# A change to a kernel

A Trainium2 kernel in raw Bass. Each change is traced through the code before it is run; then its result is given, and at the end why.

## The inputs

The reference program's inputs, by name, type and shape:

~~~text
x: float32 [2, 2048, 512]
ctx_1024: float32 [2, 77, 512]
mask_Bx1x1xS2_ff1: float32 [2, 1, 1, 77]
L0_xattn_wq: float32 [512, 512]
L0_xattn_bq: float32 [512]
L0_xattn_wk: float32 [512, 512]
L0_xattn_bk: float32 [512]
L0_xattn_wv: float32 [512, 512]
L0_xattn_bv: float32 [512]
L0_xattn_wo: float32 [512, 512]
L0_xattn_bo: float32 [512]
L0_ffn_w_q: float32 [512, 2048]
L0_ffn_bn_gamma: float32 [2048]
L0_ffn_bn_beta: float32 [2048]
L0_ffn_keys: float32 [8, 128, 2, 128]
L0_ffn_down_embed: float32 [16384, 512]
L0_ffn_up_embed: float32 [16384, 512]
~~~

## The kernel

This version passes the check below. Parts that the changes do not touch are left out, as marked.

~~~python
from contextlib import ExitStack
import concourse.bass as bass
from concourse import mybir
F32 = mybir.dt.float32
BF16 = mybir.dt.bfloat16
U32 = mybir.dt.uint32
ALU = mybir.AluOpType
ACT = mybir.ActivationFunctionType
AX = mybir.AxisListType
P = 128
B, S, D = 2, 2048, 512
SK, H = 77, 16
HD = D // H
NT = B * S // P
TPB = S // P
KC = D // P
G = 4
GK = G * SK
PH, NK, TOP = 8, 128, 8
NM = 2 * PH
QD = NM * P
NPICK = PH * TOP
LN_EPS = 1e-5
BN_EPS = 1e-5
QSCALE = float(HD) ** -0.5
SCORE_HEADS = [(0, 6), (6, 6), (12, 4)]
NCH = -(-H * SK // P)
CH = 3
FIRST_HEAD = [min(c * P // SK, H - CH) for c in range(NCH)]
VW = CH * HD
CHUNK_GROUPS = [range(c, min(c + 4, NCH)) for c in range(0, NCH, 4)]
NG = len(CHUNK_GROUPS)
SLOTS = 32
# ... lines 34 to 36 left out
RING = 4
def xattn_peer(nc, x, ctxT, mask, wq, bq, wk, bk, wv, bv, v_keep, wo, bo,
               w_q, w_qT, gammaT, betaT, keysT, table, x2_dram, out):
    x_v = x.rearrange("b (t p) d -> (b t) p d", p=P)
    out_v = out.rearrange("b (t p) d -> (b t) p d", p=P)
    with ExitStack() as persistent:
        def maker(stack, block=""):
            def sb(name, shape, dt=F32):
                return stack.enter_context(nc.sbuf_tensor(block + name, shape, dt))
            def ps(name, shape, dt=F32):
                return stack.enter_context(nc.psum_tensor(block + name, shape, dt))
            def sem(name):
                return stack.enter_context(nc.semaphore(block + name))
            return sb, ps, sem
        sb, _, sem = maker(persistent)
        amat = sb("amat", [P, KC, QD])
        flat = amat[:, :, :].rearrange("p c n -> p (c n)")
        attn_w = flat.rearrange("p (w c n) -> p w c n", w=4, c=KC)
        v_pack = flat[:, 3 * KC * D:3 * KC * D + B * NCH * VW]\
            .rearrange("p (b c n) -> p b c n", b=B, c=NCH)
        bias_row = sb("bias_row", [P, QD])
        kbd = [place.rearrange("p (g k) -> p g k", g=G)
               for place in (bias_row[:, 0:G * GK], flat[:, 2 * KC * D:2 * KC * D + G * GK])]
        rows = sb("rows", [P, SLOTS, 2 * D])
        place = rows[:, :, :].rearrange("p s n -> p (s n)")
# ... lines 62 to 69 stand in the diff
        mean_var2 = sb("mean_var2", [P, NT, 2])
        rstd2 = sb("rstd2", [P, NT])
        ones = sb("ones", [1, P])
        minus_half = sb("minus_half", [P, NM])
        w_in = sem("w_in")
        with ExitStack() as first_two:
            sb, _, sem = maker(first_two)
            x_t = sb("x_t", [P, 2, D])
            x_in = [sem(f"x_in{i}") for i in range(2)]
            mask_bias = sb("mask_bias", [P, B * SK])
            bo_b = sb("bo_b", [P, D])
            bq_s = sb("bq_s", [P, KC])
            with ExitStack() as own:
# ... lines 83 to 96 stand in the diff
                kbd, v_pack, mask_bias, bo_b, bq_s, ident, ones, minus_half):
    sb, ps, sem = make
    ctx_sb = sb("ctx_sb", [P, KC, B * SK])
    bk_sb = sb("bk_sb", [P, KC])
    bv_b = sb("bv_b", [SK, D])
# ... lines 102 to 104 left out
    k_ps = ps("k_ps", [P, KC, 512])
    v_ps = [ps(f"v_ps{b}", [SK, D]) for b in range(B)]
# ... lines 107 to 109 left out
    ctx_in, wk_in, wv_in, qo_in = sem("ctx_in"), sem("wk_in"), sem("wv_in"), sem("qo_in")
    bk_in, bv_in, small_in = sem("bk_in"), sem("bv_in"), sem("small_in")
    k_made, v_made, packed = sem("k_made"), sem("v_made"), sem("packed")
    ident_zero, ident_made, repeat_made = sem("ident_zero"), sem("ident_made"), sem("repeat_made")
    kbd_zero, kbd_made, v_biased, mask_step = (sem("kbd_zero"), sem("kbd_made"), sem("v_biased"),
                                               sem("mask_step"))
    with nc.Block() as block:
        @block.sync
        def _(sp):
            sp.dma_start(ctx_sb[:, :, :], ctxT.rearrange("(c p) n -> p c n", p=P)).then_inc(ctx_in, 16)
            sp.dma_start(attn_w[:, 2], wk.rearrange("(c p) n -> p c n", p=P)).then_inc(wk_in, 16)
            sp.dma_start(attn_w[:, 3], wv.rearrange("(c p) n -> p c n", p=P)).then_inc(wv_in, 16)
            sp.dma_start(x_t[:, 0, :], x_v[0]).then_inc(x_in[0], 16)
            sp.dma_start(attn_w[:, 0], wq.rearrange("(c p) n -> p c n", p=P)).then_inc(qo_in, 16)
            sp.dma_start(attn_w[:, 1], wo.rearrange("(c p) n -> p c n", p=P)).then_inc(qo_in, 16)
            sp.wait_ge(qo_in, 32)
        @block.scalar
        def _(act):
            act.dma_start(bk_sb[:, :], bk).then_inc(bk_in, 16)
            act.dma_start(bv_b[:, :], bv.partition_broadcast(SK)).then_inc(bv_in, 16)
            act.dma_start(bq_s[:, :], bq).then_inc(small_in, 16)
            act.dma_start(mask_bias[:, :], mask.partition_broadcast(P)).then_inc(small_in, 16)
            act.dma_start(keep_sb[:, :, :], v_keep).then_inc(small_in, 16)
            act.dma_start(bo_b[:, :], bo.partition_broadcast(P)).then_inc(small_in, 16)
        @block.gpsimd
        def _(pool):
            pool.memset(ident[:, :], 0.0).then_inc(ident_zero, 1)
            pool.memset(minus_half[:, :], -0.5)
            pool.memset(ones[:, :], 1.0)
            pool.wait_ge(ident_zero, 1)
            pool.affine_select(out=ident[:, :], in_=ident[:, :], compare_op=ALU.not_equal, fill=1.0,
                               base=0, pattern=[[-1, P]], channel_multiplier=1)\
                .then_inc(ident_made, 1)
            pool.memset(kbd[0], 0.0).then_inc(kbd_zero, 1)
            pool.wait_ge(k_made, KC)
            pool.memset(kbd[1], 0.0).then_inc(kbd_zero, 1)
        @block.tensor
        def _(pe):
# ... lines 148 to 163 left out
            for i in range(B * NCH):
                b, c = divmod(i, NCH)
                first = c * P % SK
# ... lines 167 to 169 left out
                mm = pe.matmul(pack_ps[:, bank, at:at + VW], tokens[:, first:first + P],
                               v_sb[:, b, head0:head0 + VW], start=True, stop=True)
                if at == (chunks_a_bank - 1) * VW:
                    mm.then_inc(packed, 1)
        @block.vector
        def _(dve):
# ... lines 176 to 181 left out
            for b in range(B):
                dve.wait_ge(kbd_zero, b + 1)
                for r in range(G):
                    head = slice(r * HD, (r + 1) * HD)
                    ins = dve.tensor_tensor(
                        kbd[b][head, :, r * SK:(r + 1) * SK], k_ps[head, :, b * SK:(b + 1) * SK],
                        bk_sb[head, :].unsqueeze(2).to_broadcast([HD, KC, SK]), ALU.add)
            ins.then_inc(kbd_made, 1)
            dve.wait_ge(bv_in, 16)
            for b in range(B):
                dve.wait_ge(v_made, b + 1)
                dve.tensor_tensor(v_sb[:, b, :], v_ps[b][:, :], bv_b[:, :], ALU.add)\
                   .then_inc(v_biased, 1)
            dve.wait_ge(small_in, 64)
            dve.tensor_scalar(bq_s[:, :], bq_s[:, :], QSCALE, None, ALU.mult)
            dve.tensor_scalar(mask_bias[:, :], mask_bias[:, :], -1.0, 1.0, ALU.mult, ALU.add)\
               .then_inc(mask_step, 1)
            dve.wait_ge(mask_step, 1)
            dve.tensor_scalar(mask_bias[:, :], mask_bias[:, :], -1e9, None, ALU.mult)
            for bank in range(KC):
                b, part = divmod(bank, KC // B)
                first = part * chunks_a_bank
                dve.wait_ge(packed, bank + 1)
                some = slice(first, first + chunks_a_bank)
                dve.tensor_tensor(v_pack[:, b, some, :],
# ... lines 207 to 213 stand in the diff
    xn_t = sb("xn_t", [P, D])
    xnT = sb("xnT", [P, KC, P])
    qT = sb("qT", [P, KC, P])
    zeros = sb("zeros", [1, D], BF16)
    prob_pad = sb("prob_pad", [P, 2, NCH * P])
# ... lines 219 to 224 left out
    mean_var = sb("mean_var", [P, 2, 2])
    rstd = sb("rstd", [P, 2, 1])
    var_eps = sb("var_eps", [P, 1])
    var_eps2 = sb("var_eps2", [P, 1])
    mean_var2_t = sb("mean_var2_t", [P, 2])
# ... lines 230 to 267 stand in the diff
            def load_x(t, par):
                wait(sp, "xn_done", t - 1)
                sp.dma_start(x_t[:, par, :], x_v[t]).then_inc(x_in[par], 16)
            def step(s, par, half, has, batch):
                if 1 in has:
                    load_x(s + 1, 1 - par)
                if -3 in has:
                    wait(sp, "x2_done", s - 2)
                    sp.dma_start(x2_dram[s - 3], x2_all[:, bass.ts(s - 3, D)])\
                      .then_inc(x2_out[1 - par], 16)
                if -1 in has:
                    sp.dma_start(xr_t[:, 1 - par, :], x_v[s - 1]).then_inc(xr_in[1 - par], 16)
                if isinstance(s, int) and s < KC:
                    sp.dma_start(wq2[:, s, :], w_q[s * P:(s + 1) * P, :]).then_inc(w_in, 16)
                    some = slice(s * NM // KC, (s + 1) * NM // KC)
                    sp.dma_start(wq2T[:, some, :],
                                 w_qT.rearrange("(m p) n -> p m n", p=P)[:, some, :])\
                      .then_inc(w_in, 16)
            pipeline(sp, step)
            for par in range(2):
                sp.wait_ge(x2_out[par], 16 * (NT // 2))
        @block.gpsimd
        def _(pool):
            def first_rstd(t, par):
                wait(pool, "stats_eps", t + 1)
                pool.tensor_tensor(rstd[:, par, :], var_eps[:, :], minus_half[:, 0:1], ALU.pow)\
                    .then_inc(ev["rstd_done"], 1)
            def step(s, par, half, has, batch):
                if -3 in has:
                    wait(pool, "stats2_eps", s - 2)
                    pool.tensor_tensor(rstd2[:, bass.ds(s - 3, 1)], var_eps2[:, :],
                                       minus_half[:, 0:1], ALU.pow).then_inc(ev["rstd2_done"], 1)
                if 1 in has:
                    first_rstd(s + 1, 1 - par)
                if -1 in has:
# ... lines 303 to 310 stand in the diff
                dve.wait_ge(x_in[par], (half + 1) * 16)
                carry(dve)
                dve.bn_stats(stats[:, :], x_t[:, par, :]).then_inc(ev["stats_done"], 1)
                wait(dve, "stats_done", t + 1)
                carry(dve)
# ... lines 316 to 318 left out
                dve.tensor_scalar(var_eps[:, :], mean_var[:, par, 1:2], LN_EPS, None, ALU.add)\
                   .then_inc(ev["stats_eps"], 1)
            def norm_x(t, par):
                wait(dve, "rstd_done", t + 1)
                wait(dve, "xn_turned", t)
                dve.tensor_scalar(xn_t[:, :], x_t[:, par, :], mean_var[:, par, 0:1],
                                  rstd[:, par, :], ALU.subtract, ALU.mult)\
                   .then_inc(ev["xn_done"], 1)
            def shift_scores(m, par, batch):
# ... lines 328 to 330 left out
                for i, (h0, n) in enumerate(SCORE_HEADS):
                    ins = dve.tensor_tensor(
# ... lines 333 to 335 left out
                ins.then_inc(ev["masked"], 1)
                wait(dve, "masked", m + 1)
                dve.tensor_reduce(smax[:, :], prob[:, par], AX.X, ALU.max).then_inc(ev["max_done"], 1)
                wait(dve, "max_done", m + 1)
                dve.tensor_tensor(prob[:, par], prob[:, par],
                                  smax[:, :].unsqueeze(2).to_broadcast([P, H, SK]),
                                  ALU.subtract).then_inc(ev["shifted"], 1)
            def residual(b, par):
                wait(dve, "wo_done", b + 1)
                wait(dve, "xr_bias", b + 1)
                x2 = x2_all[:, bass.ts(b, D)]
                dve.tensor_tensor(x2, att_ps[:, :], xr_t[:, par, :], ALU.add).then_inc(ev["x2_done"], 1)
# ... lines 348 to 377 left out
            def step(s, par, half, has, batch):
                if -1 in has:
                    shift_scores(s - 1, 1 - par, batch(-1))
                if -3 in has:
                    residual(s - 3, 1 - par)
                if 1 in has:
                    first_stats(s + 1, 1 - par, half + par)
                if -1 in has:
                    sum_exp(s - 1, 1 - par)
                if -2 in has:
                    norm_attention(s - 2, par)
                if 0 in has:
                    scale_q(s)
                if 1 in has:
                    norm_x(s + 1, 1 - par)
# ... lines 393 to 399 left out
        def _(act):
            def copy_probT(b, r):
                wait(act, "probT_turned", b * NG + r + 1)
                wait(act, "att_part", (b - 1) * NG + r + 1)
                n = len(CHUNK_GROUPS[r]) * P
                act.activation(probT[:, r, 0:n], probT_ps[:, r % 2, 0:n], ACT.Copy)\
                   .then_inc(ev["probT_done"], 1)
            def step(s, par, half, has, batch):
                b = s - 2
                if 0 in has:
                    wait(act, "xn_turned", s + 1)
                    wait(act, "q_done", s)
                    act.activation(xnT[:, :, :], turn_ps[:, :, :], ACT.Copy).then_inc(ev["xnT_done"], 1)
                if -1 in has:
                    wait(act, "shifted", s)
                    act.activation(prob[:, 1 - par], prob[:, 1 - par], ACT.Exp)\
                       .then_inc(ev["exp_done"], 1)
                if -2 in has:
                    for r in range(1, NG):
                        copy_probT(b, r)
                    wait(act, "att_turned", b + 1)
                    wait(act, "wo_done", b)
                    act.activation(attT[:, :, :], turn_ps[:, :, :], ACT.Copy).then_inc(ev["attT_done"], 1)
                if -1 in has:
                    copy_probT(s - 1, 0)
            pipeline(act, step)
        @block.tensor
        def _(pe):
# ... lines 428 to 433 left out
            def output(b):
                wait(pe, "attT_done", b + 1)
                for c in range(KC):
                    mm = pe.matmul(att_ps[:, :], attT[:, c, :], attn_w[:, 1, c, :],
                                   start=(c == 0), stop=(c == KC - 1))
                mm.then_inc(ev["wo_done"], 1)
            def turn_prob(b, par, r):
# ... lines 441 to 443 left out
                for i, c in enumerate(CHUNK_GROUPS[r]):
                    mm = pe.transpose(probT_ps[:, r % 2, i * P:(i + 1) * P],
                                      prob_pad[:, par, c * P:(c + 1) * P], ident[:, :])
                mm.then_inc(ev["probT_turned"], 1)
            def values(b, r, batch):
                if r == 0:
                    if isinstance(b, int) and b == 0:
                        wait(pe, "zeros_made", 1)
                    wait(pe, "x2_done", b)
                    pe.matmul(att_ps[:, :], zeros[:, 0:P], zeros[:, :], start=True, stop=False)
                wait(pe, "probT_done", b * NG + r + 1)
                for i, c in enumerate(CHUNK_GROUPS[r]):
                    head0 = FIRST_HEAD[c] * HD
                    mm = pe.matmul(att_ps[:, head0:head0 + VW], probT[:, r, i * P:(i + 1) * P],
                                   v_pack[:, batch, c, :],
                                   start=False, stop=(c == NCH - 1))
                mm.then_inc(ev["att_part"], 1)
            def project(t, j):
                if j == 0:
                    wait(pe, "xnT_done", t + 1)
                    wait(pe, "qT_done", t)
                for c in range(KC):
                    mm = pe.matmul(q_ps[:, j, :], attn_w[:, 0, c, j * P:(j + 1) * P],
                                   xnT[:, c, :], start=(c == 0), stop=(c == KC - 1))
                if j == KC - 1:
                    mm.then_inc(ev["q_done"], 1)
            def turn_attention(b):
                wait(pe, "att_normed", b + 1)
                for c in range(KC):
                    mm = pe.transpose(turn_ps[:, c, :], att[:, c * P:(c + 1) * P], ident[:, :])
                mm.then_inc(ev["att_turned"], 1)
            def score(t, batch):
                wait(pe, "qT_done", t + 1)
                wait(pe, "masked", t)
                for i, (h0, n) in enumerate(SCORE_HEADS):
                    h = h0
                    while h < h0 + n:
                        g, stop = h // G, min(h0 + n, (h // G + 1) * G)
                        mm = pe.matmul(score_ps[:, i, (h - h0) * SK:(stop - h0) * SK], qT[:, g, :],
                                       kbd[batch][:, g, (h - g * G) * SK:(stop - g * G) * SK],
# ... lines 484 to 490 stand in the diff
                if -3 in has:
                    output(s - 3)
                if now:
                    project(s, 0)
                if back2:
                    turn_prob(s - 2, par, 1)
                if now:
                    project(s, 1)
                if back2:
                    values(s - 2, 0, batch(-2))
                    turn_prob(s - 2, par, 2)
                if now:
                    project(s, 2)
                if back2:
                    values(s - 2, 1, batch(-2))
# ... lines 506 to 603 stand in the diff
    X2_RING = 4
    NQ = NM // 4
    gamma = sb("gamma", [P, NM])
    beta = sb("beta", [P, NM])
    var = sb("var", [P, NM])
    mean_q = sb("mean_q", [P, NM])
    rs = sb("rs", [P, NM])
    scale = sb("scale", [P, NM])
    offset = sb("offset", [P, NM])
    more_rows = sb("more_rows", [P, HALF, 2 * D])
    keys_sb = more_rows[:, :, :].rearrange("p s n -> p (s n)")[:, 0:QD]
    def four(n):
        g = n % GROUPS
        return more_rows if g == GROUPS - 1 else rows[:, g * HALF:(g + 1) * HALF, :]
# ... lines 618 to 620 left out
    keys_scaled, offset_wide = xnT[:, 1, 0:2], xnT[:, 1, 2:4]
# ... lines 622 to 633 left out
    expo = sb("expo", [P, PH, TOP])
    esum = sb("esum", [P, PH])
    idx = sb("idx", [P, 2, NPICK], U32)
    prob = sb("prob", [P, 2, NPICK])
# ... lines 638 to 650 stand in the diff
    y_out = [sem(f"y_out{i}") for i in range(2)]
    keys_in = sem("keys_in")
    issued = sem("issued")
# ... lines 654 to 660 stand in the diff
    def ring(t, par, half):
        return (half % 2) * 2 + par
    def run(step):
        for t in range(NT):
            step(t, t % 2, t // 2, min(3, NT - 1 - t), t == 0)
    with nc.Block() as block:
        @block.sync
        def _(sp):
            sp.dma_start(gamma[:, :], gammaT).then_inc(keys_in, 16)
            sp.dma_start(beta[:, :], betaT).then_inc(keys_in, 16)
            sp.dma_start(keys_sb[:, :], keysT).then_inc(keys_in, 16)
            def load(t, par, half):
                sp.dma_start(x2_t[:, bass.ts(ring(t, par, half), D)], x2_dram[t])\
                  .then_inc(x2_in[par], 16)
            def store(t, par, half):
# ... lines 676 to 685 left out
            with sp.Fori(0, NT // 2 - 2) as half:
                for par in range(2):
# ... lines 688 to 692 left out
                    sp.wait_ge(y_out[par], (half + 1) * 16)
# ... lines 694 to 700 left out
        def _(pool):
            pool.iota(iota_u[:, :], pattern=[[1, TOP]], base=0, channel_multiplier=0)\
                .then_inc(ev["consts"], 1)
            for q in range(NM // 4):
                some = slice(4 * q, 4 * q + 4)
                wait(pool, "var_eps", q + 1)
                pool.tensor_tensor(rs[:, some], var[:, some], minus_half[:, some], ALU.pow)\
                    .then_inc(ev["rs_done"], 1)
            for n in range(NT * HALVES):
                t, j = divmod(n, HALVES)
                if j % (HALVES // 2) == 0:
                    wait(pool, "idx_done", t * 2 + j // (HALVES // 2) + 1)
                if n >= GROUPS:
                    wait(pool, "up_done", n + 1 - GROUPS)
                if n == 6:
                    wait(pool, "amat_done", NM)
                pool.sem_inc(issued, 1)
                for k in range(HALF):
                    at = j * HALF + k
                    pool.indirect_dma_start(
                        four(n)[:, k, :], None, table[:, :],
                        bass.IndirectOffsetOnAxis(ap=idx[:, t % 2, at:at + 1], axis=0))\
                        .then_inc(row_in[n % GROUPS], 16)
        @block.vector
        def _(dve):
            def fold(q):
                some = slice(4 * q, 4 * q + 4)
                wait(dve, "rs_done", q + 1)
                dve.wait_ge(keys_in, 48)
                dve.tensor_tensor(scale[:, some], rs[:, some], gamma[:, some], ALU.mult)\
                   .then_inc(ev["scale_made"], 1)
                wait(dve, "scale_made", q + 1)
                wait(dve, "mean_done", 4 * q + 4)
                dve.tensor_tensor(offset[:, some], mean_q[:, some], scale[:, some], ALU.mult)\
                   .then_inc(ev["offset_made"], 1)
                wait(dve, "offset_made", q + 1)
                dve.tensor_tensor(offset[:, some], beta[:, some], offset[:, some], ALU.subtract)\
                   .then_inc(ev["offset_done"], 1)
            def norm_queries(q):
                wait(dve, "raw_done", q + 1)
                wait(dve, "scored", q - 1)
                wait(dve, "offset_done", q + 1)
                for i in range(4):
                    m = 4 * q + i
                    at = slice((q % 2 * 4 + i) * P, (q % 2 * 4 + i + 1) * P)
# ... lines 746 to 753 stand in the diff
                    dve.tensor_tensor_reduce(junk, y_ps[:, m % 2, :], wq2T[:, m, :], 1.0,
# ... lines 755 to 766 stand in the diff
                        fold(m // 4 - 1)
            def normed_into(out, t, par, half):
                return dve.tensor_scalar(
                    out, x2_t[:, bass.ts(ring(t, par, half), D)],
                    mean_var2[:, bass.ds(t, 1), 0:1].rearrange("p a b -> p (a b)"),
                    rstd2[:, bass.ds(t, 1)], ALU.subtract, ALU.mult)
            def norm(t, par, half):
                dve.wait_ge(x2_in[par], (half + 1) * 16)
                wait(dve, "turned", t)
                normed_into(xn[:, :], t, par, half).then_inc(ev["xn_done"], 1)
            def norm_again(t, par, half):
                return normed_into(xn_ps[:, par, :], t, par, half)
            HH = PH // 2
            def top_values(q):
                for i in range(4):
                    m = 4 * q + i
                    ins = dve.max(top_s[:, m * TOP:(m + 1) * TOP],
                                  score_ps[:, q % 2, i * NK:(i + 1) * NK])
                return ins
            def top_places(q):
                for i in range(4):
                    m = 4 * q + i
                    h = m // 2
                    ins = dve.max_index(top_i[:, h // HH, m % 2, h % HH, :],
# ... lines 791 to 800 left out
            def pair_best(d):
                for i in range(HH):
                    ins = dve.max(best[:, d * HH + i, :], flat_sums[:, i, :])
                return ins
            def pair_places(d):
                for i in range(HH):
                    h = d * HH + i
                    ins = dve.max_index(best_i[:, h * TOP:(h + 1) * TOP], best[:, h, :],
# ... lines 809 to 1002 left out
        def _(act):
            def turned(t, par):
                wait(act, "turned", t + 1)
                wait(act, "scored", (t - 1) * NQ)
                act.activation(xnT[:, par], turn_ps[:, :, :], ACT.Copy).then_inc(ev["xnT_done"], 1)
# ... lines 1008 to 1012 left out
            def sums_of_products(t, j):
                for k in range(HALF):
                    down = four(t * HALVES + j)[:, k, 0:D]
                    ins = act.activation(down, down, ACT.Copy, accum_out=hid[:, j % RING, k:k + 1])
                ins.then_inc(ev["summed"], 1)
            def step(t, par, half, more, first):
                for j in range(HALVES):
                    if first and j == 0:
                        wait(act, "multiplied", 1)
                    else:
                        wait(act, "coef_done", t * HALVES + j)
                    sums_of_products(t, j)
                    wait(act, "summed", t * HALVES + j + 1)
                    act.activation(act_h[:, j % RING, :], hid[:, j % RING, :], ACT.Gelu_apprx_tanh)\
                       .then_inc(ev["gelu_done"], 1)
                    if j in (1, 8, 10) and more >= 2:
                        seed((1, 8, 10).index(j) + 1)
                    if j == 15 and more >= 3:
                        seed(0)
# ... lines 1032 to 1037 stand in the diff
                wait(act, "a_done", m - 1)
                act.activation(keys_scaled[:, m % 2, :], keys_sb[:, m * P:(m + 1) * P], ACT.Copy,
                               scale=scale[:, m:m + 1]).then_inc(ev["scaled"], 1)
            def widen_offset(m):
                wait(act, "offset_done", m // 4 + 1)
                wait(act, "bias_done", m - 1)
                act.activation(offset_wide[:, m % 2, :], ident[:, :], ACT.Identity, scale=0.0,
                               bias=offset[:, m:m + 1]).then_inc(ev["offset_wide"], 1)
# ... lines 1046 to 1050 left out
            for m in range(NM):
                wait(act, "a_done", m + 1)
                act.activation(amat[:, :, m * P:(m + 1) * P],
                               y_ps[:, m % 2, :].rearrange("p (c n) -> p c n", c=KC), ACT.Copy)\
                   .then_inc(ev["amat_done"], 1)
                if m % 4 == 3:
                    q = m // 4
                    wait(act, "bias_done", m + 1)
                    act.activation(bias_row[:, q * 512:(q + 1) * 512], bias_ps[:, :], ACT.Copy)\
                       .then_inc(ev["bias_kept"], 1)
# ... lines 1061 to 1066 left out
            wait(act, "bias_kept", NQ)
            wait(act, "flagged", 2)
# ... lines 1069 to 1074 left out
            act.activation(ident_ps, ident[:, :], ACT.Copy).then_inc(ev["ident_kept"], 1)
            run(step)
        @block.tensor
        def _(pe):
            def queries_times_cov():
                pe.wait_ge(w_in, 32 * KC)
# ... lines 1081 to 1086 stand in the diff
                    mm.then_inc(ev["yw_done"], 1)
            def raw_queries(q):
                wait(pe, "xnT_done", 1)
                wait(pe, "normed", 4 * (q - 1))
                for i in range(4):
                    m = 4 * q + i
                    for c in range(KC):
                        mm = pe.matmul(q_ps[:, q % 2, i * P:(i + 1) * P],
                                       wq2[:, c, m * P:(m + 1) * P], xnT[:, 0, c, :],
                                       start=(c == 0), stop=(c == KC - 1))
                mm.then_inc(ev["raw_done"], 1)
            def first_scores(q):
                pe.wait_ge(keys_in, 48)
                wait(pe, "topped", q - 1)
                for i in range(4):
# ... lines 1102 to 1104 left out
                    mm = pe.matmul(score_ps[:, q % 2, i * P:(i + 1) * P], q_norm[:, at],
                                   keys_sb[:, m * P:(m + 1) * P], start=True, stop=True)
                mm.then_inc(ev["scored"], 1)
            def score_matrix(m):
                wait(pe, "offset_wide", m + 1)
                if m % 4 == 0:
                    wait(pe, "bias_kept", m // 4)
                mm = pe.matmul(bias_ps[:, (m % 4) * P:(m % 4 + 1) * P], offset_wide[:, m % 2, :],
                               keys_sb[:, m * P:(m + 1) * P], start=True, stop=True)
                mm.then_inc(ev["bias_done"], 1)
                wait(pe, "scaled", m + 1)
                wait(pe, "var_done", min(NM, NM - 1 + m))
                wait(pe, "amat_done", m - 1)
                for c in range(KC):
                    mm = pe.matmul(y_ps[:, m % 2, c * P:(c + 1) * P],
                                   wq2T[:, m, c * P:(c + 1) * P],
                                   keys_scaled[:, m % 2, :], start=True, stop=True)
                mm.then_inc(ev["a_done"], 1)
            def turn(t):
                wait(pe, "xn_done", t + 1)
                wait(pe, "xnT_done", t)
                for c in range(KC):
                    mm = pe.transpose(turn_ps[:, c, :], xn[:, c * P:(c + 1) * P], ident[:, :])
                mm.then_inc(ev["turned"], 1)
            def flag(q):
                wait(pe, "topped", q + 3)
                pe.matmul(score_ps[:, q, :], ident[:, :], amat[:, 0, 0:512], start=True, stop=True)\
                  .then_inc(ev["flagged"], 1)
            def score(t, par, q, c):
# ... lines 1134 to 1137 left out
                mm = pe.matmul(score_ps[:, q % 2, :], xnT[:, par, c, :],
                               amat[:, c, q * 512:(q + 1) * 512], start=False, stop=(c == KC - 1),
                               skip_group_check=True)
                if c == KC - 1:
                    mm.then_inc(ev["scored"], 1)
            def step(t, par, half, more, first):
                chunk_at = {0: 0, 2: 1, 8: 2, 11: 3}
                for j in range(HALVES):
                    if j == 14 and more >= 3:
                        turn(t + 3)
                    if more >= 2:
                        for c in range(2):
                            if j in chunk_at:
                                score(t + 2, par, chunk_at[j], c)
                            if j - 1 in chunk_at:
                                score(t + 2, par, chunk_at[j - 1], 2 + c)
                    if j == 0:
                        wait(pe, "y_done", t - 1)
                    wait(pe, "diag_done", t * HALVES + j + 1)
                    for k in range(HALF):
                        mm = pe.matmul(out_ps[:, par, :], diag[:, j % RING, k, :],
                                       four(t * HALVES + j)[:, k, D:2 * D],
                                       start=(j == 0 and k == 0),
# ... lines 1161 to 1166 stand in the diff
                if q > 0:
                    first_scores(q - 1)
            first_scores(NQ - 1)
            for m in range(NM):
                score_matrix(m)
            wait(pe, "amat_done", NM)
# ... lines 1173 to 1179 left out
            run(step)
def chunk_columns(np):
    keep = np.zeros((P, NCH, VW), np.float32)
    for c, first in enumerate(FIRST_HEAD):
# ... lines 1184 to 1187 left out
def kernel(x, ctx_1024, mask_Bx1x1xS2_ff1, L0_xattn_wq, L0_xattn_bq, L0_xattn_wk, L0_xattn_bk,
# ... lines 1189 to 1197 left out
    w_q = by_head(a["L0_ffn_w_q"])
# ... lines 1199 to 1218 left out
    x2_dram = nc.dram_tensor("x2_dram", (NT, P, D), F32, kind="Internal").ap()
# ... lines 1220 to 1223 left out
~~~

## The check

Each version is built for the chip and then run in the instruction-level simulator with its race detector on. The run must end, and the outputs must be finite and agree with the reference within bounds. A version can fail by a data race, a semaphore race, a deadlock, NaN or inf, wrong values, a read of memory that it has not written, or a refusal by the build. The simulator fills memory that was never written with NaN and refuses most reads of bytes that still belong to an earlier tile.

## Change 1, to the kernel above

~~~diff
--- before.py
+++ after.py
@@ -62,8 +62,10 @@
         x2_all = place[:, 0:NT * D]
         wq2 = place[:, NT * D:NT * D + KC * QD].rearrange("p (c n) -> p c n", c=KC)
         wq2T = place[:, NT * D + KC * QD:NT * D + 2 * KC * QD].rearrange("p (m n) -> p m n", m=NM)
-        cov = place[:, 0:KC * D].rearrange("p (c n) -> p c n", c=KC)
-        mu_row = place[:, KC * D:(KC + 1) * D]
+        cov = amat[:, :, QD - D:QD]
+        mu_row = bias_row[:, QD - D:QD]
+        xsum = bias_row[:, G * GK:G * GK + D]
+        inv_tokens = bias_row[:, G * GK + D:G * GK + D + P]
         junk = place[:, (KC + 1) * D:(KC + 2) * D]
         q_norm = place[:, (KC + 2) * D:(KC + 4) * D]
         ident = sb("ident", [P, P])
@@ -83,14 +85,14 @@
                 setup_block(nc, maker(own, "setup_"), ctxT, mask, wq, bq, wk, bk, wv, bv, v_keep, wo,
                             bo, x_v, x_t, x_in, attn_w, kbd, v_pack, mask_bias, bo_b, bq_s, ident,
                             ones, minus_half)
+            _, ps, _ = maker(persistent)
+            banks = ps("banks", [P, 8, 512])
             with ExitStack() as own:
-                attention_block(nc, maker(own, "attention_"), x_v, x_t, x_in, x2_dram, w_q, w_qT, attn_w, kbd,
+                attention_block(nc, maker(own, "attention_"), banks, xsum, inv_tokens, x_v, x_t, x_in, x2_dram, w_q, w_qT, attn_w, kbd,
                                 v_pack, mask_bias, bo_b, bq_s, ident, minus_half, x2_all,
                                 mean_var2, rstd2, wq2, wq2T, w_in)
         with ExitStack() as own:
-            norm_block(nc, maker(own, "norm_"), x2_all, mean_var2, rstd2, cov, mu_row)
-        with ExitStack() as own:
-            expert_block(nc, maker(own, "expert_"), table, x2_dram, out_v, keysT, gammaT, betaT,
+            expert_block(nc, maker(own, "expert_"), banks, table, x2_dram, out_v, keysT, gammaT, betaT,
                          rows, wq2, wq2T, cov, mu_row, junk, q_norm, amat, bias_row, ones,
                          ident, minus_half, mean_var2, rstd2, w_in)
 def setup_block(nc, make, ctxT, mask, wq, bq, wk, bk, wv, bv, v_keep, wo, bo, x_v, x_t, x_in, attn_w,
@@ -207,7 +209,7 @@
                                   pack_ps[:, bank, 0:chunks_a_bank * VW]
                                   .rearrange("p (c n) -> p c n", n=VW),
                                   keep_sb[:, some, :], ALU.mult)
-def attention_block(nc, make, x_v, x_t, x_in, x2_dram, w_q, w_qT, attn_w, kbd, v_pack, mask_bias, bo_b, bq_s,
+def attention_block(nc, make, banks, xsum, inv_tokens, x_v, x_t, x_in, x2_dram, w_q, w_qT, attn_w, kbd, v_pack, mask_bias, bo_b, bq_s,
                     ident, minus_half, x2_all, mean_var2, rstd2, wq2, wq2T, w_in):
     sb, ps, sem = make
     xr_t = sb("xr_t", [P, 2, D])
@@ -230,38 +232,38 @@
     smax = sb("smax", [P, H])
     ssum = sb("ssum", [P, H])
     rsum = sb("rsum", [P, 2, H])
-    score_ps = ps("score_ps", [P, len(SCORE_HEADS), 512])
-    probT_ps = ps("probT_ps", [P, 2, 512])
-    turn_ps = ps("turn_ps", [P, KC, P])
-    q_ps = ps("q_ps", [P, KC, P])
-    att_ps = ps("att_ps", [P, D])
+    score_ps = banks[:, 0:len(SCORE_HEADS), :]
+    q_ps = banks[:, 3, :].rearrange("p (c n) -> p c n", c=KC)
+    probT_ps = banks[:, 4:6, :]
+    turn_ps = banks[:, 6, :].rearrange("p (c n) -> p c n", c=KC)
+    att_ps = banks[:, 7, :]
     xr_in = [sem(f"xr_in{i}") for i in range(2)]
     x2_out = [sem(f"x2_out{i}") for i in range(2)]
     names = """stats_done stats_aggr stats_eps rstd_done xn_done xn_turned xnT_done q_done qT_done
         score_done masked max_done shifted exp_done sum_done rsum_done probT_turned probT_done
         att_part att_normed att_turned attT_done wo_done xr_bias x2_done stats2_done stats2_aggr
-        stats2_eps rstd2_done mean_var2_kept zeros_made tick""".split()
+        stats2_eps rstd2_done mean_var2_kept zeros_made xn2_done xsum_done sums_ready tick""".split()
     ev = {n: sem(n) for n in names}
     def wait(eng, name, count):
         if not isinstance(count, int) or count > 0:
             eng.wait_ge(ev[name], count)
     def carry(eng):
         eng.sem_inc(ev["tick"], 1)
+    def straight(steps, step):
+        for s in steps:
+            has = {i for i in range(-4, 2) if 0 <= s + i < NT}
+            step(s, s % 2, s // 2, has, lambda i, s=s: (s + i) // TPB)
     def pipeline(eng, step):
-        def straight(steps):
-            for s in steps:
-                has = {i for i in range(-3, 2) if 0 <= s + i < NT}
-                step(s, s % 2, s // 2, has, lambda i, s=s: (s + i) // TPB)
         after = 0
         for batch in range(B):
             first = batch * TPB // 2 + (2 if batch == 0 else 1)
             end = (batch + 1) * TPB // 2 - (0 if batch + 1 < B else 1)
-            straight(range(after, 2 * first))
+            straight(range(after, 2 * first), step)
             with eng.Fori(first, end) as half:
                 for par in range(2):
-                    step(half * 2 + par, par, half, set(range(-3, 2)), lambda i, batch=batch: batch)
+                    step(half * 2 + par, par, half, set(range(-4, 2)), lambda i, batch=batch: batch)
             after = 2 * end
-        straight(range(after, NT + 3))
+        straight(range(after, NT + 3), step)
     with nc.Block() as block:
         @block.sync
         def _(sp):
@@ -303,8 +305,24 @@
                     pool.wait_ge(xr_in[1 - par], (half + par) * 16)
                     pool.tensor_tensor(xr_t[:, 1 - par, :], xr_t[:, 1 - par, :], bo_b[:, :],
                                        ALU.add).then_inc(ev["xr_bias"], 1)
+                if -4 in has:
+                    norm_x2(s - 4, par, half - 2)
+            def norm_x2(t, par, half):
+                x2 = x2_all[:, bass.ts(t, D)]
+                wait(pool, "rstd2_done", t + 1)
+                wait(pool, "mean_var2_kept", t + 1)
+                pool.wait_ge(x2_out[par], (half + 1) * 16)
+                pool.tensor_scalar(x2, x2, mean_var2[:, bass.ds(t, 1), 0:1].rearrange("p a b -> p (a b)"),
+                                   rstd2[:, bass.ds(t, 1)], ALU.subtract, ALU.mult)\
+                    .then_inc(ev["xn2_done"], 1)
+                wait(pool, "xn2_done", t + 1)
+                wait(pool, "xsum_done", t)
+                pool.tensor_tensor(xsum, xsum, x2, ALU.add).then_inc(ev["xsum_done"], 1)
+            pool.memset(xsum, 0.0)
+            pool.memset(inv_tokens, 1.0 / (NT * P)).then_inc(ev["sums_ready"], 1)
+            wait(pool, "sums_ready", 1)
             first_rstd(0, 0)
-            pipeline(pool, step)
+            straight(range(NT + 4), step)
         @block.vector
         def _(dve):
             def first_stats(t, par, half):
@@ -484,7 +502,20 @@
                                        start=True, stop=True)
                         h = stop
                 mm.then_inc(ev["score_done"], 1)
+            moments_left = list(range(NT))
+            def second_moments(tiles, first=False):
+                if first:
+                    wait(pe, "masked", NT)
+                    wait(pe, "qT_done", NT)
+                for _ in range(tiles):
+                    t = moments_left.pop(0)
+                    wait(pe, "xn2_done", t + 1)
+                    x2 = x2_all[:, bass.ts(t, D)]
+                    for j in range(KC):
+                        pe.matmul(banks[:, j, j * P:D], x2[:, j * P:(j + 1) * P], x2[:, j * P:D],
+                                  start=(t == 0), stop=(t == NT - 1))
             def step(s, par, half, has, batch):
+                draining = isinstance(s, int) and s >= NT
                 now, back2 = 0 in has, -2 in has
                 if now:
                     turn_x(s)
@@ -506,98 +537,23 @@
                     values(s - 2, 2, batch(-2))
                 if now:
                     project(s, 3)
+                if draining and s < NT + 2:
+                    second_moments(2, first=(s == NT))
                 if back2:
                     turn_attention(s - 2)
+                if draining and s < NT + 2:
+                    second_moments(2)
                 if -1 in has:
                     turn_prob(s - 1, 1 - par, 0)
                 if now:
                     score(s, batch(0))
             pipeline(pe, step)
-def norm_block(nc, make, x2_all, mean_var2, rstd2, cov, mu_row):
-    sb, ps, sem = make
-    xn2_t = sb("xn2_t", [P, 2, D])
-    xsum = sb("xsum", [P, D])
-    inv_tokens = sb("inv_tokens", [P, P])
-    shift = sb("shift", [P, KC, D])
-    mu = sb("mu", [P, KC])
-    neg_mu = sb("neg_mu", [P, KC])
-    cov_ps = ps("cov_ps", [P, KC, D])
-    mu_row_ps = ps("mu_row_ps", [P, D])
-    mu_ps = ps("mu_ps", [P, KC])
-    ev = {n: sem(n) for n in """xn2_made cov_part xsum_done consts mu_done mu_copied neg_mu_done
-        shift_done cov_made pool_chain""".split()}
-    def wait(eng, name, count):
-        if not isinstance(count, int) or count > 0:
-            eng.wait_ge(ev[name], count)
-    def tiles(eng, step):
-        step(0, 0, True, False)
-        step(1, 1, False, False)
-        with eng.Fori(1, NT // 2 - 1) as half:
-            for par in range(2):
-                step(half * 2 + par, par, False, False)
-        step(NT - 2, 0, False, False)
-        step(NT - 1, 1, False, True)
-    with nc.Block() as block:
-        @block.gpsimd
-        def _(pool):
-            pool.memset(xsum[:, :], 0.0).then_inc(ev["pool_chain"], 1)
-            pool.memset(inv_tokens[:, :], 1.0 / (NT * P)).then_inc(ev["consts"], 1)
-            wait(pool, "pool_chain", 1)
-            def step(t, par, first, final):
-                wait(pool, "xn2_made", t + 1)
-                wait(pool, "xsum_done", t)
-                pool.tensor_tensor(xsum[:, :], xsum[:, :], xn2_t[:, par, :], ALU.add)\
-                    .then_inc(ev["xsum_done"], 1)
-            tiles(pool, step)
-        @block.tensor
-        def _(pe):
-            def step(t, par, first, final):
-                wait(pe, "xn2_made", t + 1)
-                for j in range(KC):
-                    mm = pe.matmul(cov_ps[:, j, j * P:D], xn2_t[:, par, j * P:(j + 1) * P],
-                                   xn2_t[:, par, j * P:D], start=first, stop=final)
-                mm.then_inc(ev["cov_part"], 1)
-            tiles(pe, step)
+            second_moments(len(moments_left) - 1)
+            wait(pe, "x2_done", NT)
             wait(pe, "xsum_done", NT)
-            wait(pe, "consts", 1)
-            pe.matmul(mu_row_ps[:, :], inv_tokens[:, :], xsum[:, :], start=True, stop=True)
-            for c in range(KC):
-                mm = pe.matmul(mu_ps[:, c:c + 1], xsum[:, c * P:(c + 1) * P], inv_tokens[:, 0:1],
-                               start=True, stop=True)
-            mm.then_inc(ev["mu_done"], 1)
-        @block.scalar
-        def _(act):
-            wait(act, "neg_mu_done", 1)
-            for j in range(KC):
-                act.activation(shift[:, j, j * P:D], mu_row_ps[:, j * P:D], ACT.Copy,
-                               scale=neg_mu[:, j:j + 1]).then_inc(ev["shift_done"], 1)
-            act.activation(mu_row, mu_row_ps[:, :], ACT.Copy)
-        @block.vector
-        def _(dve):
-            def step(t, par, first, final):
-                wait(dve, "cov_part", t - 1)
-                wait(dve, "xsum_done", t - 1)
-                dve.tensor_scalar(xn2_t[:, par, :], x2_all[:, bass.ts(t, D)],
-                                  mean_var2[:, bass.ds(t, 1), 0:1].rearrange("p a b -> p (a b)"),
-                                  rstd2[:, bass.ds(t, 1)], ALU.subtract, ALU.mult)\
-                   .then_inc(ev["xn2_made"], 1)
-            tiles(dve, step)
-            wait(dve, "mu_done", 1)
-            dve.tensor_copy(mu[:, :], mu_ps[:, :]).then_inc(ev["mu_copied"], 1)
-            wait(dve, "mu_copied", 1)
-            dve.tensor_scalar(neg_mu[:, :], mu[:, :], -1.0, None, ALU.mult)\
-               .then_inc(ev["neg_mu_done"], 1)
-            wait(dve, "cov_part", NT)
-            for j in range(KC):
-                wait(dve, "shift_done", j + 1)
-                dve.scalar_tensor_tensor(out=cov[:, j, j * P:D], in0=cov_ps[:, j, j * P:D],
-                                         scalar=1.0 / (NT * P), in1=shift[:, j, j * P:D],
-                                         op0=ALU.mult, op1=ALU.add).then_inc(ev["cov_made"], 1)
-            for j in range(KC - 1):
-                wait(dve, "cov_made", j + 1)
-                dve.tensor_scalar(cov[:, j, (j + 1) * P:D], cov[:, j, (j + 1) * P:D], 2.0, None,
-                                  ALU.mult)
-def expert_block(nc, make, table, x2_dram, out_v, keysT, gammaT, betaT, rows, wq2, wq2T, cov,
+            pe.matmul(att_ps, inv_tokens, xsum, start=True, stop=True)
+            second_moments(1)
+def expert_block(nc, make, banks, table, x2_dram, out_v, keysT, gammaT, betaT, rows, wq2, wq2T, cov,
                  mu_row, junk, q_norm, amat, bias_row, ones, ident, minus_half, mean_var2, rstd2,
                  w_in):
     sb, ps, sem = make
@@ -638,13 +594,13 @@
     hid = sb("hid", [P, RING, HALF])
     act_h = sb("act_h", [P, RING, HALF])
     coef = sb("coef", [P, RING, HALF])
-    score_ps = ps("score_ps", [P, 2, 512])
-    turn_ps = ps("turn_ps", [P, KC, P])
-    xn_ps = ps("xn_ps", [P, 2, D])
-    out_ps = ps("out_ps", [P, 2, D])
+    score_ps = banks[:, 0:2, :]
+    turn_ps = banks[:, 2, :].rearrange("p (c n) -> p c n", c=KC)
+    bias_ps = banks[:, 3, :]
+    out_ps = banks[:, 4:6, :]
+    xn_ps = banks[:, 6:8, :]
     y_ps = out_ps
     q_ps = xn_ps
-    bias_ps = ps("bias_ps", [P, 512])
     ident_ps = bias_ps[:, 0:P]
     row_in = [sem(f"row_in{i}") for i in range(GROUPS)]
     x2_in = [sem(f"x2_in{i}") for i in range(2)]
@@ -654,7 +610,8 @@
     ev = {n: sem(n) for n in """xn_done turned xnT_done scored seeded topped early_done shifted
         exp_done idx_done multiplied summed ident_kept gelu_done coef_done diag_done up_done y_done consts yw_done var_done
         mean_done var_eps rs_done scale_made offset_made offset_done raw_done normed scaled bias_done
-        bias_kept a_done amat_done flagged offset_wide""".split()}
+        bias_kept a_done amat_done flagged offset_wide cov_kept act_kept mu_kept
+        squared""".split()}
     def wait(eng, name, count):
         if not isinstance(count, int) or count > 0:
             eng.wait_ge(ev[name], count)
@@ -746,8 +703,16 @@
                     dve.tensor_scalar(q_norm[:, at], q_ps[:, q % 2, i * P:(i + 1) * P],
                                       scale[:, m:m + 1], offset[:, m:m + 1], ALU.mult, ALU.add)\
                        .then_inc(ev["normed"], 1)
+            def keep_moments(j):
+                own, beside = slice(j * P, (j + 1) * P), slice((j + 1) * P, D)
+                dve.tensor_scalar(cov[:, j, own], banks[:, j, own], 1.0 / (NT * P), None, ALU.mult)
+                dve.tensor_scalar(cov[:, j, beside], banks[:, j, beside], 2.0 / (NT * P), None, ALU.mult)\
+                   .then_inc(ev["cov_kept"], 1)
             def query_moments():
+                keep_moments(1)
+                keep_moments(2)
                 dve.wait_ge(w_in, 32 * KC)
+                wait(dve, "mu_kept", 1)
                 for m in range(NM):
                     wait(dve, "yw_done", m + 1)
                     wait(dve, "mean_done", m)
@@ -755,12 +720,18 @@
                                              0.0, ALU.mult, ALU.add, var[:, m:m + 1])\
                        .then_inc(ev["var_done"], 1)
                     wait(dve, "var_done", m + 1)
-                    if m % 4 == 3:
-                        dve.tensor_scalar(var[:, m - 3:m + 1], var[:, m - 3:m + 1], BN_EPS, None,
-                                          ALU.add).then_inc(ev["var_eps"], 1)
                     dve.tensor_tensor_reduce(junk, mu_row, wq2T[:, m, :], 1.0, 0.0,
                                              ALU.mult, ALU.add, mean_q[:, m:m + 1])\
                        .then_inc(ev["mean_done"], 1)
+                    if m % 4 == 3:
+                        some = slice(m - 3, m + 1)
+                        wait(dve, "mean_done", m + 1)
+                        dve.tensor_tensor(scale[:, some], mean_q[:, some], mean_q[:, some], ALU.mult)\
+                           .then_inc(ev["squared"], 1)
+                        wait(dve, "squared", m // 4 + 1)
+                        dve.scalar_tensor_tensor(out=var[:, some], in0=var[:, some], scalar=BN_EPS,
+                                                 in1=scale[:, some], op0=ALU.add, op1=ALU.subtract)\
+                           .then_inc(ev["var_eps"], 1)
                     if m == 1:
                         norm(0, 0, 0)
                     if m % 4 == 1 and m > 4:
@@ -1032,6 +1003,16 @@
                         turned(t + 3, 1 - par)
                     if j == 7 and more >= 1:
                         exponents()
+            def keep_moments(j):
+                own, beside = slice(j * P, (j + 1) * P), slice((j + 1) * P, D)
+                ins = act.activation(cov[:, j, own], banks[:, j, own], ACT.Copy, scale=1.0 / (NT * P))
+                if j < KC - 1:
+                    ins = act.activation(cov[:, j, beside], banks[:, j, beside], ACT.Copy,
+                                         scale=2.0 / (NT * P))
+                ins.then_inc(ev["act_kept"], 1)
+            keep_moments(0)
+            keep_moments(3)
+            act.activation(mu_row, banks[:, 7, :], ACT.Copy).then_inc(ev["mu_kept"], 1)
             turned(0, 0)
             def scale_keys(m):
                 wait(act, "offset_done", m // 4 + 1)
@@ -1081,6 +1062,11 @@
                 for m in range(NM):
                     wait(pe, "var_done", m - 1)
                     for j in range(KC):
+                        if m == 0:
+                            if j in (0, 3):
+                                wait(pe, "act_kept", 1 + j // 3)
+                            else:
+                                wait(pe, "cov_kept", j)
                         mm = pe.matmul(y_ps[:, m % 2, j * P:D], wq2[:, j, m * P:(m + 1) * P],
                                        cov[:, j, j * P:D], start=(j == 0), stop=(j == KC - 1),
                                        skip_group_check=True)
@@ -1161,6 +1147,7 @@
                                        stop=(j == HALVES - 1 and k == HALF - 1))
                     mm.then_inc(ev["up_done"], 1)
             queries_times_cov()
+            wait(pe, "mu_kept", 1)
             turn(0)
             for q in range(NQ):
                 raw_queries(q)
~~~

### Trace

1. The hunks, in order.
- Layout: `cov` moves to `amat[:, :, QD - D:QD]`, `mu_row` to `bias_row` 1536:2048, `xsum` to `bias_row` 1232:1744, `inv_tokens` to 1744:1872.
- Driver: one persistent PSUM tensor `banks` of 8 banks; `norm_block` is dropped.
- Attention PSUM: scores in banks 0-2, q 3, probT 4-5, turn 6, att 7. New semaphores are `xn2_done`, `xsum_done` and `sums_ready`; `has` now reaches -4.
- Pool: `norm_x2` rewrites `x2_all` in place after waiting on `x2_out`, then adds into `xsum`. Pool is now unrolled over `range(NT + 4)`.
- PE: `second_moments` accumulates in banks 0-3, and the mean goes to bank 7.
- Expert: PSUM views, `keep_moments` on DVE and ACT, variance as E[y²] minus mean², waits `act_kept`, `cov_kept`, `mu_kept`, `squared`.

2. Space. `banks` is 8 x 512 x 4 bytes = 16 KiB per partition, all of PSUM. It is taken after the setup stack has closed. The attention views use 3+1+2+1+1 = 8 banks and the expert views 2+1+1+2+2 = 8, with every other printed PSUM allocation of these two blocks removed. SBUF shrinks. This closes.

3. Overlays in `bias_row`. `G * GK` = 4*308 = 1232, so `kbd[0]` ends where `xsum` begins. `mu_row` overlaps `xsum` and `inv_tokens`, but ACT writes it in the expert block, after the attention Block in which PE reads both. The later write of `bias_row` 1536:2048 waits for `bias_done` 16. That needs `offset_done` 4, hence `mean_done` 16, the last read of `mu_row`. This closes.

4. `cov` inside `amat`. Attention weights occupy all 8192 columns of `flat`, but the first write of `cov` is in the expert block. The `amat` copies for m = 12..15 overwrite `cov` after `a_done`, whose matmuls follow `queries_times_cov` on PE; the Trainium skill's TensorE page says matmuls start and complete in program order. This closes.

5. Hand-over of banks in the expert block. ACT reads 0, 3, 7; DVE reads 1, 2. PE first writes `y_ps` = banks 4-5. At m = 0 it waits `act_kept` 1, `cov_kept` 1, `cov_kept` 2 and `act_kept` 2 for j = 0..3, matching the order of the increments. Then `wait(pe, "mu_kept", 1)` precedes `raw_queries`, which writes banks 6-7. Scores into banks 0-1, turn into 2 and bias into 3 all follow these waits. No collision.

6. Variance arithmetic. `cov[:, j, own]` is scaled by 1/N and `beside` by 2/N, so the triangular product gives E[y²]. At m = 3 DVE waits `mean_done` 4, squares into `scale[0:4]`, waits `squared` 1, then writes var + eps - mean². `fold` rewrites `scale` only after `rs_done`, which follows `var_eps`. Values are consistent.

7. PE in the drain. At s = 32, `second_moments(2, first=True)` waits `masked` 32 and `qT_done` 32. `score(31)` ran in PE step 31, so DVE step 32 can begin with `shift_scores(31)`; no cycle appears. Steps 32 and 33 take 4 tiles each (0..7), the tail takes 23 (8..30), then `x2_done` 32 frees bank 7, and tile 31 closes the groups with `stop`. Banks 0-3 each hold one group, started at t = 0. This closes.

8. Pool operands. `norm_x2` works in SBUF only, with two fp32 `[P, 1]` scalars. It waits `rstd2_done` and `mean_var2_kept` at t + 1; the writer of the latter is in lines left out, though the name existed before. `xsum` is zeroed ahead of `sums_ready`, and each add waits `xsum_done` t. At s = 35, t = 31 is reached.

9. The wait on the store. SP issues `sp.dma_start(x2_dram[s - 3], ...).then_inc(x2_out[1 - par], 16)`, so tile t increments `x2_out[t % 2]`. Pool at s = t + 4 runs `pool.wait_ge(x2_out[par], (half + 1) * 16)` with half = t//2. For t = 0 that is `x2_out[0]` >= 16; for t = 10, >= 96; for t = 31, `x2_out[1]` >= 256. The numbers are right. Question: can the store of tile t + 2, on the same semaphore, be in flight before Pool's wait for tile t has passed?

10. Take t = 10. Tile 12 is stored in SP step 15 after `wait(sp, "x2_done", s - 2)`, that is 13. SP itself waits on `x2_out` only at the end of its stream. `residual(12)` is in DVE step 15 and waits `wo_done` 13 and `xr_bias` 13. Pool makes `xr_bias` 13 in step s = 13, before `norm_x2(9)`.

11. DVE must also have finished step 14, whose `norm_x(15)` waits `rstd_done` 16. Pool gives that by `first_rstd(15)` in step 14, which is printed ahead of `norm_x2(10)` in the same step. SP's `load_x(16)` in step 15 waits `xn_done` 15, satisfied by `norm_x(14)`. In DVE step 15, `residual(12)` comes before `first_stats(16)`, so nothing printed there needs Pool step 15. The left-out lines 348-377 hold the second statistics. Their natural wait before reusing `var_eps2` for tile 12 would be `rstd2_done` 12, which Pool step 14 also gives ahead of `norm_x2(10)`; that is not visible.

12. So Pool may stand at `x2_out[0]` >= 96 in step 14 while SP issues the store of tile 12, which also adds 16 to `x2_out[0]`. Could the store of tile 10 be known to have landed by then? No wait on `x2_out` printed ahead of these says so. The Trainium skill's DMA page says completion is not FIFO per issuing engine and that, with two DMAs in flight on one semaphore, a wait for the earlier can be met by increments of the later. If nothing else orders the two stores, tile 12's increments can meet the wait meant for tile 10.

13. Comparison with the other semaphores. `xr_in` is safe: the load of tile s - 1 follows `x2_done` s - 2, so tile s - 3 was consumed. `x_in` is safe through `xn_done`. `w_in`, `qo_in`, `small_in` and `keys_in` are waited at their totals. Before the change `x2_out` too was waited only at 16 * 16; the new intermediate wait is what would expose it.

14. Consequence: if the wait passes early, Pool's in-place `tensor_scalar` overwrites `x2_all` while the store still reads it. That memory race would follow from the semaphore fault, and ordinary simulated timing would probably give right values. Early stores show the same shape: for t = 0, tile 2 is stored in SP step 5 and Pool waits at the end of its step 4.

15. Weighing: layout, PSUM hand-over, arithmetic and termination all close. What is left is the wait on `x2_out`, which increments of the two stores could meet if nothing orders them. It is a property of the ordering rather than of one timing, so a race detector should report it, unless it treats stores of one queue as completing in order or an unseen line adds an edge. The forecast is a semaphore race, with the data race on `x2_all` as its shadow.

Verdict before the run: it fails with a semaphore race (chance of passing: 27 in 100).

### Result

The version passed the check. It also gave the right result on a Trainium2 chip.

## Why change 1 passed

A near version failed with a data race:

~~~text
PsumBankConflict: PSUM bank conflict (core 0): DVE READ(banks) and the earlier Activation READ(banks) both use PSUM bank 0, partitions 0-31, and nothing orders them: the earlier instruction is Activation instruction #199 and engine DVE is only synchronized with Activation instructions through #198.
Prior Instruction I-16378 : ACT Activation out=[dt.float32@amat_set+1664:[[8192, 128], [1, 384]]] in=[dt.float32@banks_set+128:[[4096, 128], [1, 384]], 0, 0.00048828125, 0] func=ActivationFunctionType.Copy  update:S[expert_cov_doubled]++1
[cut]
~~~

From that version to this one (the hunks that bear on the fault; one other is left out):

~~~diff
--- before.py
+++ after.py
@@ -704,10 +704,12 @@
                                       scale[:, m:m + 1], offset[:, m:m + 1], ALU.mult, ALU.add)\
                        .then_inc(ev["normed"], 1)
-            def own_blocks():
-                for j in range(KC):
-                    dve.tensor_scalar(cov[:, j, j * P:(j + 1) * P], banks[:, j, j * P:(j + 1) * P],
-                                      1.0 / (NT * P), None, ALU.mult).then_inc(ev["cov_kept"], 1)
+            def keep_moments(j):
+                own, beside = slice(j * P, (j + 1) * P), slice((j + 1) * P, D)
+                dve.tensor_scalar(cov[:, j, own], banks[:, j, own], 1.0 / (NT * P), None, ALU.mult)
+                dve.tensor_scalar(cov[:, j, beside], banks[:, j, beside], 2.0 / (NT * P), None, ALU.mult)\
+                   .then_inc(ev["cov_kept"], 1)
             def query_moments():
-                own_blocks()
+                keep_moments(1)
+                keep_moments(2)
                 dve.wait_ge(w_in, 32 * KC)
                 wait(dve, "mu_kept", 1)
@@ -1002,7 +1004,13 @@
                     if j == 7 and more >= 1:
                         exponents()
-            for j in range(KC - 1):
-                act.activation(cov[:, j, (j + 1) * P:D], banks[:, j, (j + 1) * P:D], ACT.Copy,
-                               scale=2.0 / (NT * P)).then_inc(ev["cov_doubled"], 1)
+            def keep_moments(j):
+                own, beside = slice(j * P, (j + 1) * P), slice((j + 1) * P, D)
+                ins = act.activation(cov[:, j, own], banks[:, j, own], ACT.Copy, scale=1.0 / (NT * P))
+                if j < KC - 1:
+                    ins = act.activation(cov[:, j, beside], banks[:, j, beside], ACT.Copy,
+                                         scale=2.0 / (NT * P))
+                ins.then_inc(ev["act_kept"], 1)
+            keep_moments(0)
+            keep_moments(3)
             act.activation(mu_row, banks[:, 7, :], ACT.Copy).then_inc(ev["mu_kept"], 1)
             turned(0, 0)
@@ -1056,6 +1064,8 @@
                     for j in range(KC):
                         if m == 0:
-                            wait(pe, "cov_kept", j + 1)
-                            wait(pe, "cov_doubled", min(j + 1, KC - 1))
+                            if j in (0, 3):
+                                wait(pe, "act_kept", 1 + j // 3)
+                            else:
+                                wait(pe, "cov_kept", j)
                         mm = pe.matmul(y_ps[:, m % 2, j * P:D], wq2[:, j, m * P:(m + 1) * P],
                                        cov[:, j, j * P:D], start=(j == 0), stop=(j == KC - 1),
~~~

The easiest place to break is the start of the expert block, where ACT and DVE both empty the moment banks with no wait between them. The version is safe there because each bank has one reader. ACT runs `keep_moments(0)`, `keep_moments(3)` and the copy of `banks[:, 7, :]`; DVE runs `keep_moments(1)` and `keep_moments(2)`.

The near version split banks 0 to 2 by columns. DVE read `banks[:, j, j * P:(j + 1) * P]`, while ACT read `banks[:, j, (j + 1) * P:D]`. Its message names the ACT read at offset 128, 384 columns, scale 0.00048828125 = 2/4096, which is bank 0 with j = 0, against a DVE read of bank 0. Disjoint columns do not help: the PSUM page of the Trainium skill says that two engines on one bank and quadrant collide, reads against reads included. Message and page agree.

PE is held by `wait(pe, "act_kept", 1 + j // 3)` and `wait(pe, "cov_kept", j)` at m = 0, which cover ACT's first and second increments and DVE's two. `wait(pe, "mu_kept", 1)` then protects bank 7 before `raw_queries`.

In attention, `masked` 32, `qT_done` 32 and `x2_done` 32 free banks 0-2, 3 and 7 before PE reuses them.

The trace in hindsight. Step 15 and the verdict went wrong. They took the DMA page's rule, that a later DMA's increments can fill an earlier wait, to hold for two stores that the printed lines order. The printed lines do leave the store of tile 12 unordered with `pool.wait_ge(x2_out[par], (half + 1) * 16)` for tile 10, but they order it behind the store of tile 10: SP issues the `xr_t` load of tile 12 behind that store in step 13, Pool waits for that load before `xr_bias` 13, and SP stores tile 12 only after `x2_done` 13. By the DMA page each engine's increment lands only after that engine's earlier writes, so the full count of that load likely also shows that the store of tile 10 has landed; no run isolates this.

Step 13 also passed over `x2_in`. Its loads go to a ring of four slots with two semaphores, and `dve.wait_ge(x2_in[par], (half + 1) * 16)` is an intermediate count too. That pointed to the same pattern in the passing kernel, though the lines fixing the load distance are left out. The passing version still has the `x2_out` pattern. By the DMA page the hazard would remain if nothing ordered the two stores, but the `xr_t` load and the waits named above do; the correct chip run alone would show only that it did not show itself there. Step 5 had closed the real bank risk correctly.

To carry over. When several engines empty PSUM banks without waits between them, check that no bank is read by two of them, since disjoint columns of one bank still collide. When same-queue DMAs share a semaphore, check whether a waited DMA issued between them on that queue and the same engines already orders them, before applying the DMA page's hazard.
